# A change to a kernel

A Trainium2 kernel in raw Bass. Each change is traced through the code before it is run; then its result is given, and at the end why.

## The inputs

From the reference program:

~~~python
kernel_name = 'mk_rec_standalone_d1_rec_r8_f6aee1'
~~~

The reference program's inputs, by name, type and shape:

~~~text
r_items: int32 [1024, 50]
r_inputs: int32 [1024, 50]
r_alias_inputs: int32 [1024, 50]
L0_rec_item_features: float32 [12501, 128]
L0_rec_adj_row: int32 [150000]
L0_rec_adj_col: int32 [150000]
L0_rec_adj_val: float32 [150000]
L0_rec_emb: float32 [12501, 128]
L0_rec_w_1: float32 [256, 128]
L0_rec_w_2: float32 [128, 1]
L0_rec_glu1_w: float32 [128, 128]
L0_rec_glu1_b: float32 [128]
L0_rec_glu2_w: float32 [128, 128]
~~~

## The kernel

This version passes the check below. Parts that the changes do not touch are left out, as marked.

~~~python
from contextlib import ExitStack
import numpy as np
import concourse.bass as bass
from concourse import mybir
F32 = mybir.dt.float32
BF16 = mybir.dt.bfloat16
F16 = mybir.dt.float16
I32 = mybir.dt.int32
ALU = mybir.AluOpType
ACT = mybir.ActivationFunctionType
AX = mybir.AxisListType
P = 128
N, D = 12501, 128
E = 150000
EP = 125
EC = E // EP
R = 256
NB = -(-N // R)
NBLK = NB * R // P
FULL, LAST = N // P, N % P
GS = 8
SUB = 10
SC = GS * SUB
CHUNKS = [80, 160, 320, 320, 320]
assert sum(CHUNKS) == EC
W = 4
RING = 4
PW = 5
ROUND = W * RING
PTURN = PW * RING
CAPS = [-(-((EP * c + NB * (P - 1)) // P) // ROUND) * ROUND for c in CHUNKS]
CMAX, CAPMAX = max(CHUNKS), max(CAPS)
TILES = sum(CAPS)
TPAD = TILES + ROUND
TILE0 = [sum(CAPS[:k]) for k in range(len(CAPS) + 1)]
COL0 = [sum(CHUNKS[:k]) for k in range(len(CHUNKS) + 1)]
K = len(CHUNKS)
MID = CAPMAX // 2
LO = 11
COLBITS = 14
QT = -(-CAPMAX // P)
B, L = 1024, 50
ST = B // P
OBW = 512
OB = -(-N // OBW)
OG = 5
SG = 4
SGS = [(l, min(SG, L - l)) for l in range(0, L, SG)]
NG = len(SGS)
GL = 10
PIECES = 7
TR = NBLK // SG
W_K, EPS = 12.0, 1e-12
assert OB == 5 * OG and NBLK % PIECES == 0 and ST % 2 == 0
def sub_units(n):
    return n // SC
def build(nc, x, out):
    ctx = ExitStack()
    with ctx:
        def sb(name, shape, dt):
            return ctx.enter_context(nc.sbuf_tensor(name, shape, dt))
        def sem(name):
            return ctx.enter_context(nc.semaphore(name))
        WORDS = 48640
        arena = sb("arena", [P, WORDS], F32)
        top = [0]
        def view(words, shape, dt, at=None, parts=P):
            start = top[0] if at is None else at
            if at is None:
                top[0] += words
            assert start + words <= WORDS, (start, words)
            v = arena[0:parts, start:start + words]
            if dt is not F32:
                v = v.bitcast(dt)
            names = " ".join("abcd"[:len(shape)])
            sizes = {"abcd"[n]: s for n, s in enumerate(shape)}
            if len(shape) > 1:
                v = v.rearrange(f"p ({names}) -> p {names}", **sizes)
            return v
        ACCW = NBLK * D
        acc = view(ACCW, [ACCW], F32)[:, 0:NBLK * D]
        low = top[0]
        rows = view(EC, [EC], I32)
        cols = view(EC, [EC], I32)
        vals = view(EC, [EC], F32)
        lo, hi, v1, v2, v3, qf, tf, t0, t1, pk = (view(CMAX, [CMAX], F32 if n < 7 else I32) for n in range(10))
        r1 = view(CMAX, [CMAX], F32)
        binb = view(CMAX // 2, [CMAX], BF16)
        vb = view(CMAX // 2, [CMAX], BF16)
        oh = view(CMAX * NB // 2, [CMAX, NB], BF16)
        GMAX = CMAX // GS
        before = view(SC * NB // 2, [SUB, GS, NB], BF16)
        cnt_w = NB * GMAX
        cnt_at = top[0]
        top[0] += cnt_w
        inc_at = top[0]
        top[0] += cnt_w
        picked = view(2 * GS * NB, [2, GS, NB], F32)
        rst_at = top[0]
        oht = view(2 * PW * CAPMAX // 2, [2, PW, CAPMAX], BF16)
        ohq = view(2 * PW * P // 2, [2, PW, P], BF16)
        ohi = view(2 * PW * 2 * P // 2, [2, PW, 2 * P], F16)
        ohv = view(2 * PW * 3 * P // 2, [2, PW, 3 * P], BF16)
        high = top[0]
        idx_s = view(TPAD, [TPAD], I32)
        row_s = view(TPAD, [TPAD], F32)
        val_s = view(TPAD, [TPAD], F32)
        gath = view(RING * W * D, [RING, W, D], F32)
        hot = view(2 * W * R, [2, W, R], F32)
        total = view(ACCW, [ACCW], F32, at=low)
        seq = [view(L * D, [L, D], F32, at=a) for a in (0, low + ACCW)]
        stage = view(2 * OG * OBW, [2, OG * OBW], F32, at=L * D)
        nh_at = low + ACCW + L * D
        nh = view(L * P, [L * P], F32, at=nh_at)
        items_i, alias_i, inputs_i = (view(ST * L, [ST, L], I32, at=nh_at + n * ST * L) for n in range(3))
        wrap = view(ST * L, [ST, L], F32, at=nh_at + 3 * ST * L)
        top[0] = nh_at + L * P
        items_f = view(ST * L, [ST, L], F32)
        alias_f = view(ST * L, [ST, L], F32)
# ... lines 120 to 123 left out
        top[0] = high
# ... lines 125 to 153 left out
        iota_q = sb("iota_q", [P, P], BF16)
# ... lines 155 to 159 left out
        ones_b = sb("ones_b", [P, P], BF16)
        zero_b = sb("zero_b", [P, P], BF16)
        ones_f = sb("ones_f", [P, P], F32)
        def bank(name):
            return ctx.enter_context(nc.psum_tensor(name, [P, 512], F32))
        ps_idx, ps_val = bank("ps_idx"), bank("ps_val")
        ps_rank = [bank("ps_rank0"), bank("ps_rank1")]
        ps_app = [ctx.enter_context(nc.psum_tensor(f"ps_app{n}", [P, W, R], F32)) for n in range(2)]
        s_rows, s_cols, s_vals = sem("rows_in"), sem("cols_in"), sem("vals_in")
        s_const = sem("constants_made")
        s_cz = sem("constants_cleared")
        s_dve = sem("vector_step")
        s_oh = sem("bins_onehot")
        s_ct = sem("group_counts")
        s_ctc = sem("group_counts_copied")
        s_cum = sem("prefix_counts")
        s_binof = sem("bin_of_tile")
        s_row1 = sem("bin_row_turned")
        s_tab = sem("bin_table_stored")
        s_before = sem("before_in_group")
        s_rank = sem("ranks_summed")
        s_pick = sem("ranks_picked")
        s_pd = sem("perm_onehots")
        s_pa = sem("perm_values")
        s_pm = sem("perm_matmuls")
        s_pz = sem("perm_banks_done")
        s_ev = sem("perm_banks_read")
        s_idx = sem("indices_in_ring")
        s_g = [sem(f"gathered{n}") for n in range(RING)]
        s_hot = sem("rows_onehot")
        s_mm = sem("tile_products")
        s_add = sem("halves_added")
# ... lines 192 to 232 left out
        h1 = nc.dram_tensor("h1_rows", [NBLK * P, D], F32, kind="Internal").ap()
        comb = nc.dram_tensor("combined_rows", [NBLK * P, D], F32, kind="Internal").ap()
# ... lines 235 to 238 left out
        ps_score = [ps_app[1][:, 2 * n:2 * n + 2, :].rearrange("p a b -> p (a b)") for n in range(2)]
        def wait(eng, s, value):
            if not isinstance(value, int) or value > 0:
                eng.wait_ge(s, value)
        def session_steps(eng, step):
            step(0, 0, None)
            with eng.Fori(0, (ST - 2) // 2) as i:
                step(2 * i + 1, 1, (i, 0))
                step(2 * i + 2, 0, (i, 1))
            step(ST - 1, 1, ((ST - 2) // 2, 0))
        LASTC = ((ST - 1) // 2, 1)
        def score_block(c, j):
            i, par = c
            n = OB * par + j
            return n % 2, OB * i + n // 2 + 1, j * OBW, min(OBW, N - j * OBW)
        def evacuate_scores(eng, mine, c, j):
# ... lines 255 to 262 left out
            dst = stage[:, m % 2, (j % OG) * OBW:(j % OG) * OBW + w]
            scale = rsc[:, par:par + 1]
            if mine:
                ins = eng.activation(dst, ps_score[b][:, 0:w], ACT.Copy, scale=scale)
            else:
                ins = eng.tensor_scalar(dst, ps_score[b][:, 0:w], scale, None, ALU.mult)
            ins.then_inc(s_scev[b], 1)
        halves = [c // W for c in CAPS]
        units = [c // PW for c in CHUNKS]
        phases = halves + [TILES // W]
        idx_base = [sum(phases[:n]) + RING * n for n in range(K + 2)]
        hot_base = [sum(phases[:n]) + 2 * n for n in range(K + 2)]
        mm_base = [sum(phases[:n]) for n in range(K + 2)]
        unit_base = [sum(units[:n]) for n in range(K + 1)]
        subs = [c // SC for c in CHUNKS]
        sub_base = [sum(subs[:n]) for n in range(K + 1)]
        block = ctx.enter_context(nc.Block())
        def loop(eng, count, body, start=0):
            if count > start:
                with eng.Fori(start, count) as i:
                    body(i)
        def merged(eng, k, apply_turn, perm_turn):
            a = CAPS[k] // ROUND
            p = CHUNKS[k + 1] // PTURN if k + 1 < K else 0
            both = min(a, p)
            def two(i):
                for h in range(RING):
                    apply_turn(k, i, h)
                    perm_turn(k + 1, i, h)
            loop(eng, both, two)
            loop(eng, a, lambda i: [apply_turn(k, i, h) for h in range(RING)], both)
            loop(eng, p, lambda i: [perm_turn(k + 1, i, h) for h in range(RING)], both)
        @block.sync
        def _(sp):
            sp.dma_start(rows[0:EP, :], x["row"].rearrange("(p j) -> p j", p=EP)).then_inc(s_rows, 16)
            sp.dma_start(cols[0:EP, :], x["col"].rearrange("(p j) -> p j", p=EP)).then_inc(s_cols, 16)
            sp.dma_start(vals[0:EP, :], x["val"].rearrange("(p j) -> p j", p=EP)).then_inc(s_vals, 16)
            for t, src in ((w1a, x["w1"][0:P, :]), (w1b, x["w1"][P:2 * P, :]), (g1, x["g1"]), (g2, x["g2"]),
                           (pos, x["emb"][0:L, :]), (w2, x["w2"])):
                sp.dma_start(t[:], src).then_inc(s_w, 16)
            sp.dma_start(gb[:], x["gb"].rearrange("(p a) -> p a", a=1)).then_inc(s_w, 16)
            def load_table(dst, src, s):
                v = dst.rearrange("p (b d) -> p b d", d=D)
                sp.dma_start(v[:, 0:FULL, :], src[0:FULL * P, :].rearrange("(b p) d -> p b d", p=P)).then_inc(s, 16)
                sp.dma_start(v[0:LAST, FULL, :], src[FULL * P:N, :]).then_inc(s, 16)
            sp.wait_ge(s_sorted, 1)
            load_table(total, x["emb"], s_emb)
            for dst, src in ((items_i, "items"), (alias_i, "alias"), (inputs_i, "inputs")):
                sp.dma_start(dst, x[src].rearrange("(t p) l -> p t l", p=P)).then_inc(s_ids, 16)
            sp.wait_ge(s_h1, 1)
            sp.dma_start(h1.rearrange("(b p) d -> p b d", p=P),
                         acc.rearrange("p (b d) -> p b d", d=D)).then_inc(s_h1w, 16)
            sp.wait_ge(s_h1w, 16)
            sp.wait_ge(s_total, 1)
            load_table(acc, x["feat"], s_feat)
            comb_v = comb.rearrange("(b p) d -> p b d", p=P)
            for q in range(PIECES):
                w = NBLK // PIECES
                sp.wait_ge(s_comb, q + 1)
                sp.dma_start(comb_v[:, q * w:q * w + w, :],
                             acc[:, q * w * D:(q + 1) * w * D].rearrange("p (b d) -> p b d", d=D)).then_inc(s_combw, 16)
            sp.sem_inc(s_free, 2)
            def store_scores(c):
                i, par = c
                for q in range(OB // OG):
                    m = OG * par + q
                    j = q * OG + OG - 1
                    n = OB * par + j
                    sp.wait_ge(s_scev[0], OB * i + n // 2 + 1)
                    sp.sem_inc(s_staged, 1)
                    sp.wait_ge(s_scev[1], OB * i + (n + 1) // 2)
                    sp.sem_inc(s_staged, 1)
                    w = min(OG * OBW, N - q * OG * OBW)
                    sp.dma_start(out[bass.ds((2 * i + par) * P, P), q * OG * OBW:q * OG * OBW + w],
                                 stage[:, m % 2, 0:w]).then_inc(s_out[m % 2], 16)
                    sp.wait_ge(s_out[m % 2], 16 * (OG * i + m // 2 + 1))
                    sp.sem_inc(s_free, 1)
            with sp.Fori(0, ST // 2) as i:
                store_scores((i, 0))
                store_scores((i, 1))
        @block.gpsimd
        def _(pool):
            kw = dict(allow_small_or_imprecise_dtypes=True)
            pool.iota(iota_bin[:], [[1, NB]], base=0, channel_multiplier=0, **kw).then_inc(s_const, 1)
            pool.iota(iota_q[:], [[1, P]], base=0, channel_multiplier=0, **kw).then_inc(s_const, 1)
            pool.iota(iota_t[:], [[1, CAPMAX]], base=-MID, channel_multiplier=0, **kw).then_inc(s_const, 1)
            pool.iota(iota_r[:], [[1, R]], base=0, channel_multiplier=0, **kw).then_inc(s_const, 1)
            pool.iota(iota_tq[:], [[P, QT]], base=0, channel_multiplier=1, **kw).then_inc(s_const, 1)
            pool.memset(ones_b[:], 1.0).then_inc(s_cz, 1)
            pool.memset(ones_f[:], 1.0).then_inc(s_cz, 1)
            pool.memset(zero_b[:], 0.0).then_inc(s_cz, 1)
            pool.memset(ident[:], 0.0).then_inc(s_cz, 1)
            pool.wait_ge(s_cz, 4)
            pool.affine_select(out=ident[:], in_=ident[:], compare_op=ALU.not_equal, fill=1.0,
                               base=0, pattern=[[-1, P]], channel_multiplier=1).then_inc(s_const, 1)
            pool.affine_select(out=below[:], in_=ones_b[:], compare_op=ALU.is_ge, fill=0.0,
                               base=-1, pattern=[[1, P]], channel_multiplier=-1).then_inc(s_const, 1)
            for k in range(K + 1):
                table = x["emb"] if k < K else h1
                if k == K:
                    pool.wait_ge(s_h1w, 16)
                def turn(i):
                    for h in range(RING):
                        pool.wait_ge(s_idx, idx_base[k] + i * RING + h + 1)
                        pool.sem_inc(s_cz, 1)
                        for u in range(W):
                            n = h * W + u
                            pool.indirect_dma_start(
                                out=gath[:, h, u, :], out_offset=None, in_=table[:, :],
                                in_offset=bass.IndirectOffsetOnAxis(ap=iring[:, n:n + 1], axis=0),
                            ).then_inc(s_g[h], 16)
                loop(pool, phases[k] // RING, turn)
            pool.wait_ge(s_combw, 16 * PIECES)
            with pool.Fori(0, ST // 2) as i:
                for par in range(2):
                    pool.wait_ge(s_sidx, 2 * i + par + 1)
                    pool.sem_inc(s_cz, 1)
                    for l in range(L):
                        pool.indirect_dma_start(
                            out=seq[par][:, l, :], out_offset=None, in_=comb[:, :],
                            in_offset=bass.IndirectOffsetOnAxis(ap=idx50[:, par, l:l + 1], axis=0),
                        ).then_inc(s_seq[par][l // GL], 16)
        CONSTS = 7
        @block.vector
        def _(dve):
            steps = [0]
            def link(ins):
                steps[0] = steps[0] + 1
                ins.then_inc(s_dve, 1)
                dve.wait_ge(s_dve, steps[0])
            def counted_loop(count, per, body):
                start = steps[0]
                with dve.Fori(0, count) as i:
                    steps[0] = start + i * per
                    body(i)
                steps[0] = start + count * per
            def prep(k):
                c, at = CHUNKS[k], slice(COL0[k], COL0[k + 1])
                e = slice(0, EP)
                if k == 0:
                    dve.wait_ge(s_rows, 16)
                link(dve.tensor_scalar(t0[e, 0:c], rows[e, at], 8, None, ALU.arith_shift_right))
                dve.tensor_copy(binb[e, 0:c], t0[e, 0:c])
                link(dve.tensor_scalar(t1[e, 0:c], rows[e, at], R - 1, None, ALU.bitwise_and))
                if k == 0:
                    dve.wait_ge(s_cols, 16)
                link(dve.scalar_tensor_tensor(out=pk[e, 0:c], in0=t1[e, 0:c], scalar=float(1 << COLBITS),
                                              in1=cols[e, at], op0=ALU.mult, op1=ALU.add))
                link(dve.tensor_scalar(t0[e, 0:c], pk[e, 0:c], (1 << LO) - 1, None, ALU.bitwise_and))
                link(dve.tensor_scalar(t1[e, 0:c], pk[e, 0:c], LO, None, ALU.arith_shift_right))
                dve.tensor_scalar(lo[e, 0:c], t0[e, 0:c], 1.0 / 64, None, ALU.mult)
                dve.tensor_scalar(hi[e, 0:c], t1[e, 0:c], float(1 << LO) / 64, None, ALU.mult)
                if k == 0:
                    dve.wait_ge(s_vals, 16)
                link(dve.tensor_copy(vb[e, 0:c], vals[e, at]))
                dve.tensor_copy(v1[e, 0:c], vb[e, 0:c])
                link(dve.tensor_tensor(r1[e, 0:c], vals[e, at], vb[e, 0:c], ALU.subtract))
                link(dve.tensor_copy(vb[e, 0:c], r1[e, 0:c]))
                dve.tensor_copy(v2[e, 0:c], vb[e, 0:c])
                link(dve.tensor_tensor(v3[e, 0:c], r1[e, 0:c], vb[e, 0:c], ALU.subtract))
            def rank(k):
                c, e = CHUNKS[k], slice(0, EP)
                G = c // GS
                cnt = view(cnt_w, [cnt_w], F32, at=cnt_at)[:, 0:NB * G]
                inc = view(cnt_w, [cnt_w], F32, at=inc_at)[:, 0:NB * G]
                rst = view(cnt_w, [cnt_w], F32, at=rst_at)[:, 0:NB * G]
                cnt3, inc3, rst3 = (v.rearrange("p (b g) -> p b g", g=G) for v in (cnt, inc, rst))
                def onehot(i):
                    at = bass.ds(i * SC, SC)
                    dve.tensor_tensor(oh[e, at, :], binb[e, at].unsqueeze(2).to_broadcast([EP, SC, NB]),
                                      iota_bin[e, :].unsqueeze(1).to_broadcast([EP, SC, NB]),
                                      ALU.is_equal).then_inc(s_oh, 1)
                loop(dve, subs[k], onehot)
                link(dve.memset(rst, 1.0))
                link(dve.memset(rst3[:, :, 0:1], 0.0))
                dve.wait_ge(s_ctc, 1 + sub_base[k + 1])
                link(dve.tensor_tensor_scan(inc, rst, cnt, 0.0, ALU.mult, ALU.add))
                link(dve.tensor_scalar(tiles_i[:].unsqueeze(2), inc3[:, :, G - 1:G], float(P - 1), None, ALU.add))
                link(dve.tensor_scalar(tiles_i[:], tiles_i[:], 7, None, ALU.arith_shift_right))
                link(dve.tensor_copy(tiles_f[:], tiles_i[:]))
                link(dve.tensor_tensor_scan(tiles_inc[:], ones_f[:, 0:NB], tiles_f[:], 0.0, ALU.mult, ALU.add))
                link(dve.tensor_tensor(base[:], tiles_inc[:], tiles_f[:], ALU.subtract))
                link(dve.tensor_scalar(base[:], base[:], float(P), None, ALU.mult))
                link(dve.tensor_tensor(inc, inc, cnt, ALU.subtract))
                dve.tensor_tensor(cnt3, inc3, base[:].unsqueeze(2).to_broadcast([P, NB, G]),
                                  ALU.add).then_inc(s_cum, 1)
                link(dve.tensor_tensor(past[:], iota_tq[:].unsqueeze(2).to_broadcast([P, QT, NB - 1]),
                                       tiles_inc[:, 0:NB - 1].unsqueeze(1).to_broadcast([P, QT, NB - 1]),
                                       ALU.is_ge))
                link(dve.tensor_reduce(bin_of[:], past[:], AX.X, ALU.add))
                dve.tensor_scalar(bin_of[:], bin_of[:], float(R), None, ALU.mult).then_inc(s_binof, 1)
                dve.wait_ge(s_row1, k + 1)
                dve.tensor_copy(tab[0:1, TILE0[k]:TILE0[k + 1]], ps_rank[1][0:1, 0:CAPS[k]]).then_inc(s_tab, 1)
                link(dve.memset(before[e, :, 0, :], 0.0))
                def sub_batch(i):
                    for s in range(1, GS):
                        ins = dve.tensor_tensor(before[e, :, s, :], before[e, :, s - 1, :],
                                                oh[e, bass.ds(i * SC, SC), :].rearrange(
                                                    "p (g s) b -> p g s b", s=GS)[:, :, s - 1, :], ALU.add)
                        if s < GS - 1:
                            link(ins)
                    ins.then_inc(s_before, 1)
                    for g in range(SUB):
                        n = g % 2
                        dve.wait_ge(s_rank, sub_base[k] * SUB + i * SUB + g + 1)
                        ins = dve.tensor_tensor(
                            picked[e, n], ps_rank[n][e, 0:GS * NB].rearrange("p (s b) -> p s b", b=NB),
                            oh[e, bass.ds(i * SC + g * GS, GS), :], ALU.mult)
                        ins.then_inc(s_pick, 1)
                        dve.wait_ge(s_pick, 2 + sub_base[k] * SUB + i * SUB + g + 1)
                        dve.tensor_reduce(r1[e, bass.ds(i * SC + g * GS, GS)], picked[e, n], AX.X, ALU.add)
                counted_loop(subs[k], GS - 2, sub_batch)
                link(dve.memset(picked[0:1, 0, 0, 0:1], 0.0))
                link(dve.tensor_copy(pk[e, 0:c], r1[e, 0:c]))
                link(dve.tensor_scalar(t0[e, 0:c], pk[e, 0:c], 7, None, ALU.arith_shift_right))
                link(dve.tensor_scalar(t1[e, 0:c], pk[e, 0:c], P - 1, None, ALU.bitwise_and))
                dve.tensor_scalar(tf[e, 0:c], t0[e, 0:c], float(-MID), None, ALU.add)
                link(dve.tensor_copy(qf[e, 0:c], t1[e, 0:c]))
            def perm_turn(k, i, h):
                e, n, cap = slice(0, EP), h % 2, CAPS[k]
                dve.wait_ge(s_pm, unit_base[k] + i * RING + h + 1)
                for u in range(PW):
                    at = bass.ds(i * PTURN + h * PW + u, 1)
                    dve.tensor_scalar(ohq[e, n, u, :], iota_q[e, :], qf[e, at], None, ALU.is_equal)
                    dve.tensor_scalar(ohi[e, n, u, 0:P], iota_q[e, :], qf[e, at], lo[e, at],
                                      ALU.is_equal, ALU.mult)
                    dve.tensor_scalar(ohi[e, n, u, P:2 * P], iota_q[e, :], qf[e, at], hi[e, at],
                                      ALU.is_equal, ALU.mult)
                    ins = dve.tensor_scalar(oht[e, n, u, 0:cap], iota_t[e, 0:cap], tf[e, at], None,
                                            ALU.is_equal)
                ins.then_inc(s_pd, 1)
            def evacuate(k):
                cap, at = CAPS[k], slice(TILE0[k], TILE0[k + 1])
                dve.wait_ge(s_pz, k + 1)
                word = arena[:, cnt_at:cnt_at + cap].bitcast(I32)
                part = arena[:, inc_at:inc_at + cap].bitcast(I32)
                link(dve.tensor_scalar(word, ps_idx[:, 0:cap], 64.0, None, ALU.mult))
                link(dve.tensor_scalar(idx_s[:, at], word, (1 << COLBITS) - 1, None, ALU.bitwise_and))
                link(dve.tensor_scalar(part, word, COLBITS, None, ALU.arith_shift_right))
                link(dve.tensor_copy(row_s[:, at], part))
                link(dve.tensor_copy(val_s[:, at], ps_val[:, 0:cap]))
                link(dve.memset(picked[0:1, 0, 0, 0:1], 0.0))
                dve.sem_inc(s_ev, 1)
            def fill(t, h):
                dve.tensor_copy(iring[:, h * W:h * W + W], idx_s[:, bass.ds(t, W)]).then_inc(s_idx, 1)
            def make_hot(t, n, u):
                at = bass.ds(t, 1)
                return dve.tensor_scalar(hot[:, n, u, :], iota_r[:], row_s[:, at], val_s[:, at],
                                         ALU.is_equal, ALU.mult)
            def start_apply(k):
                first = TILE0[k] if k < K else 0
                if k:
                    dve.wait_ge(s_idx, idx_base[k])
                    dve.wait_ge(s_hot, hot_base[k])
                for h in range(RING):
                    fill(first + h * W, h)
                for n in range(2):
                    for u in range(W):
                        ins = make_hot(first + n * W + u, n, u)
                    ins.then_inc(s_hot, 1)
            regs = [[dve.alloc_register(f"bin_{h}_{u}") for u in range(W)] for h in range(RING)]
            def apply_turn(k, i, h):
# ... lines 525 to 529 left out
                offs = [dve.snap(r, min_val=0, max_val=(NB - 1) * R) for r in regs[h]]
                dve.wait_ge(s_mm, mm_base[k] + i * RING + h + 1)
                fill(t + ROUND, h)
                for u in range(W):
                    part = target(k)[:, bass.ds(offs[u], R)]
                    dve.wait_ge(s_acc, 1 + done + i * ROUND + h * W + u)
                    ins = dve.tensor_tensor(part, part, ps_app[n][:, u, :], ALU.add)
                    ins.then_inc(s_acc, 1)
                    last = make_hot(t + 2 * W + u, n, u)
                last.then_inc(s_hot, 1)
                dve.wait_ge(s_acc, 1 + done + i * ROUND + h * W + W)
                dve.sem_inc(s_add, 1)
            def target(k):
                return acc if k < K else total
            link(dve.memset(acc, 0.0))
            link(dve.memset(idx_s, 0))
            link(dve.memset(row_s, 0.0))
            link(dve.memset(val_s, 0.0))
            link(dve.memset(tab[:], 0))
            dve.sem_inc(s_acc, 1)
            dve.sem_inc(s_add, 2)
            dve.sem_inc(s_pick, 2)
            dve.wait_ge(s_const, CONSTS)
            prep(0)
            rank(0)
            loop(dve, CHUNKS[0] // PTURN, lambda i: [perm_turn(0, i, h) for h in range(RING)])
            evacuate(0)
            for k in range(K):
                start_apply(k)
                if k + 1 < K:
                    prep(k + 1)
                    rank(k + 1)
                else:
                    link(dve.memset(total[:, FULL * D:NBLK * D], 0.0))
                    dve.sem_inc(s_sorted, 1)
                merged(dve, k, apply_turn, perm_turn)
                if k + 1 < K:
                    evacuate(k + 1)
            dve.sem_inc(s_h1, 1)
            dve.wait_ge(s_emb, 32)
            dve.tensor_tensor(total, total, acc, ALU.add).then_inc(s_total, 1)
            dve.wait_ge(s_ids, 48)
            link(dve.tensor_copy(items_f, items_i))
            link(dve.tensor_scalar(wrap, items_f, 0.0, float(N), ALU.is_lt, ALU.mult))
            link(dve.tensor_tensor(items_f, items_f, wrap, ALU.add))
            link(dve.tensor_scalar(items_f, items_f, 0.0, float(N - 1), ALU.max, ALU.min))
            link(dve.tensor_copy(alias_f, alias_i))
# ... lines 577 to 583 left out
            def select(i):
                dve.wait_ge(s_sel, ST * i + 1)
                for t in range(ST):
                    dve.scalar_tensor_tensor(out=scrap[:, t, :], in0=iota_r[:, 0:L], scalar=alias_f[:, t, bass.ds(i, 1)],
                                             in1=items_f[:, t, :], op0=ALU.is_equal, op1=ALU.mult,
                                             accum_out=idx_f[:, t, bass.ds(i, 1)]).then_inc(s_sel, 1)
            loop(dve, L, lambda i: [select(i), [apply_turn(K, i, h) for h in range(RING)]])
            loop(dve, phases[K] // RING, lambda i: [apply_turn(K, i, h) for h in range(RING)], L)
            dve.wait_ge(s_sel, 1 + ST * L)
            dve.wait_ge(s_feat, 32)
            w = NBLK // PIECES * D
            for q in range(PIECES):
                at = slice(q * w, q * w + w)
                dve.scalar_tensor_tensor(out=acc[:, at], in0=total[:, at], scalar=1.0 / 3, in1=acc[:, at],
                                         op0=ALU.mult, op1=ALU.add).then_inc(s_comb, 1)
            def fill_session(t, par):
                dve.tensor_copy(idx50[:, par, :], idx_f[:, t, :] if isinstance(t, int) else
                                idx_f[:, bass.ds(t, 1), :].rearrange("p a l -> p (a l)")).then_inc(s_sidx, 1)
            fill_session(0, 0)
            dve.wait_ge(s_combw, 16 * PIECES)
# ... lines 604 to 608 left out
            total3 = total.rearrange("p (b d) -> p b d", d=D)
            def scale_rows(first, count, n, r):
                wait(dve, s_turned, r - 1)
                dve.tensor_tensor(turn_in[:, n, 0:count, :], total3[:, bass.ds(first, count), :],
                                  row_n[:, bass.ds(first, count)].unsqueeze(2).to_broadcast([P, count, D]),
                                  ALU.mult).then_inc(s_scaled, 1)
            scale_rows(0, SG, 0, 0)
            scale_rows(SG, SG, 1, 1)
            def scale_two(i):
                for n in range(2):
                    scale_rows(i * 2 * SG + n * SG, SG, n, 2 * i + n)
            loop(dve, TR // 2, scale_two, 1)
            scale_rows(TR * SG, NBLK - TR * SG, 0, TR)
            def session(t, par, c):
                for g, (l0, wl) in enumerate(SGS):
                    n = (par * NG + g) % 2
                    dve.wait_ge(s_tr, t * NG + g + 1)
                    wait(dve, s_m1, t * NG + g - 1)
                    dve.tensor_copy(seq_t[:, n, 0:wl * P], ps_turn[n][:, 0:wl * P]).then_inc(s_seqt, 1)
                    for l in range(l0, l0 + wl):
# ... lines 629 to 635 left out
                    if c:
                        for j in (2 * g, 2 * g + 1):
                            if j < OB:
                                evacuate_scores(dve, 0, c, j)
                wait(dve, s_ht, t)
                dve.tensor_scalar(hs_n, hs, cinv[:, bass.ds(t, 1)], None, ALU.mult).then_inc(s_hsn, 1)
                dve.wait_ge(s_bt, t * NG + NG)
                link(dve.tensor_tensor(beta, ps_beta, mask[:, bass.ds(t, 1), :].rearrange("p a l -> p (a l)"), ALU.mult))
# ... lines 644 to 659 left out
                dve.sem_inc(s_rsc, 1)
            per = 2 * L + 1 + 3
            first = steps[0]
            def step(t, par, c):
                steps[0] = first + t * per
                session(t, par, c)
            session_steps(dve, step)
            steps[0] = first + ST * per
            for j in range(OB):
                evacuate_scores(dve, 0, LASTC, j)
        @block.tensor
        def _(pe):
            pe.wait_ge(s_const, CONSTS)
            pe.sem_inc(s_pm, 2)
            pe.wait_ge(s_w, 16 * 7)
            pe.transpose(ps_app[0][:, 0, 0:P], g1[:], ident[:])
            pe.transpose(ps_app[0][:, 0, P:2 * P], g2[:], ident[:])
            pe.transpose(ps_app[0][:, 1, 0:L], pos[:], ident[0:L, 0:L]).then_inc(s_wt, 1)
            pe.wait_ge(s_wtc, 3)
            pe.matmul(ps_app[0][:, 1, L:2 * L], w1a[:], pos_t[:], start=True, stop=True).then_inc(s_wt, 1)
            pe.wait_ge(s_wtc, 4)
            def rank(k):
                c = CHUNKS[k]
                G = c // GS
                cnt3 = view(cnt_w, [cnt_w], F32, at=cnt_at)[:, 0:NB * G].rearrange("p (b g) -> p b g", g=G)
                pe.wait_ge(s_pick, 2 + sub_base[k] * SUB)
                def counts(i):
                    pe.wait_ge(s_oh, sub_base[k] + i + 1)
                    pe.wait_ge(s_ctc, 1 + sub_base[k] + i)
                    o = oh[0:EP, bass.ds(i * SC, SC), :].rearrange("p (g s) b -> p g s b", s=GS)
                    for s in range(GS):
                        ins = pe.matmul(ps_rank[0][:, 0:SUB * NB], ones_b[0:EP, :], o[:, :, s, :],
                                        start=(s == 0), stop=(s == GS - 1))
                    ins.then_inc(s_ct, 1)
                loop(pe, subs[k], counts)
                pe.wait_ge(s_binof, k + 1)
                for q in range(-(-CAPS[k] // P)):
                    w = min(P, CAPS[k] - q * P)
                    ins = pe.matmul(ps_rank[1][0:1, q * P:q * P + w], bin_of[:, q:q + 1], ident[:, 0:w],
                                    start=True, stop=True)
                ins.then_inc(s_row1, 1)
                pe.wait_ge(s_cum, k + 1)
                pe.wait_ge(s_tab, k + 1)
                def sub_batch(i):
                    pe.wait_ge(s_before, sub_base[k] + i + 1)
                    for g in range(SUB):
                        n = g % 2
                        pe.wait_ge(s_pick, sub_base[k] * SUB + i * SUB + g + 1)
                        dst = ps_rank[n][0:EP, 0:GS * NB]
                        pe.matmul(dst, below[0:EP, 0:EP], oh[0:EP, bass.ds(i * SC + g * GS, GS), :],
                                  start=True, stop=False)
                        pe.matmul(dst, ones_b[0:EP, 0:EP], before[0:EP, g, :, :], start=False, stop=False)
                        cum = cnt3[0:1, :, bass.ds(i * SUB + g, 1)].rearrange("p b g -> p g b")
                        pe.matmul(dst, ones_f[0:1, 0:EP], cum.to_broadcast([1, GS, NB]),
                                  start=False, stop=True).then_inc(s_rank, 1)
                loop(pe, subs[k], sub_batch)
            def open_banks(k):
                if k:
                    pe.wait_ge(s_ev, k)
                for b in (ps_idx, ps_val):
                    pe.matmul(b[:, 0:CAPS[k]], zero_b[:, :], iota_t[:, 0:CAPS[k]], start=True, stop=False,
                              skip_group_check=True)
            def perm_turn(k, i, h):
                n, cap = h % 2, CAPS[k]
                pe.wait_ge(s_pa, unit_base[k] + i * RING + h + 1)
                for u in range(PW):
                    o = oht[0:EP, n, u, 0:cap]
                    for m in range(2):
                        pe.matmul(ps_idx[:, 0:cap], ohi[0:EP, n, u, m * P:m * P + P], o,
                                  start=False, stop=False, skip_group_check=True)
                    for m in range(3):
                        ins = pe.matmul(ps_val[:, 0:cap], ohv[0:EP, n, u, m * P:m * P + P], o,
                                        start=False, stop=False, skip_group_check=True)
                ins.then_inc(s_pm, 1)
            def close_banks(k):
                for b in (ps_idx, ps_val):
                    ins = pe.matmul(b[:, 0:CAPS[k]], zero_b[:, :], iota_t[:, 0:CAPS[k]], start=False, stop=True,
                                    skip_group_check=True)
                ins.then_inc(s_pz, 1)
            def apply_turn(k, i, h):
                n = h % 2
                used = mm_base[k] // RING * 64
                pe.wait_ge(s_hot, hot_base[k] + i * RING + h + 1)
                pe.wait_ge(s_g[h], used + i * 64 + 64)
                pe.wait_ge(s_add, mm_base[k] + i * RING + h + 1)
                for u in range(W):
                    for r in range(R // P):
                        ins = pe.matmul(ps_app[n][:, u, r * P:r * P + P], hot[:, n, u, r * P:r * P + P],
                                        gath[:, h, u, :], start=True, stop=True)
                ins.then_inc(s_mm, 1)
# ... lines 750 to 760 left out
            loop(pe, phases[K] // RING, lambda i: [apply_turn(K, i, h) for h in range(RING)])
            def turn_rows(count, n, r):
                pe.wait_ge(s_scaled, r + 1)
                wait(pe, s_norm, r - 1)
                for b in range(count):
                    ins = pe.transpose(ps_turn[n][:, b * P:b * P + P], turn_in[:, n, b, :], ident[:])
                ins.then_inc(s_turned, 1)
# ... lines 768 to 772 left out
            def scores(c, j):
                i, par = c
                b, n, at, w = score_block(c, j)
                if j == 0:
                    pe.wait_ge(s_sstc, 2 * i + par + 1)
                wait(pe, s_scev[b], n - 1)
                pe.matmul(ps_score[b][:, 0:w], sess_t[:, par, :], total[:, at:at + w],
                          start=True, stop=True).then_inc(s_sc[b], 1)
            def session(t, par, c):
                half = t // 2 if isinstance(t, int) else c[0] + (1 - par)
                def hidden(g):
                    l0, wl = SGS[g]
                    pe.wait_ge(s_seqt, t * NG + g + 1)
                    wait(pe, s_psm, t * 2 * NG + g - 1)
                    pe.matmul(ps_hid[g % 2][:, 0:wl * P], w1b[:], seq_t[:, (par * NG + g) % 2, 0:wl * P],
                              start=True, stop=True).then_inc(s_m1, 1)
                for g, (l0, wl) in enumerate(SGS):
                    n = (par * NG + g) % 2
                    wait(pe, s_seqt, t * NG + g - 1)
                    for l in range(l0, l0 + wl):
                        if l % GL == 0:
# ... lines 794 to 806 left out
                def gates(g):
                    l0, wl = SGS[g]
                    pe.wait_ge(s_psm, t * 2 * NG + NG + g + 1)
                    n = (par * NG + g) % 2
                    for l in range(l0, l0 + wl):
                        ins = pe.matmul(ps_beta[:, l:l + 1], gate[:, n, (l - l0) * P:(l - l0 + 1) * P], w2[:],
                                        start=True, stop=True)
                    ins.then_inc(s_bt, 1)
                for g, (l0, wl) in enumerate(SGS):
                    use = NG + g
                    pe.wait_ge(s_psm, t * 2 * NG + max(g + 1, use - 1))
                    dst = ps_hid[use % 2][:, 0:wl * P]
                    pe.matmul(dst, g1_t[:], nh[:, l0 * P:(l0 + wl) * P], start=True, stop=False)
# ... lines 820 to 830 left out
        def _(act):
            act.sem_inc(s_ctc, 1)
            def counts(k):
                G = CHUNKS[k] // GS
                cnt3 = view(cnt_w, [cnt_w], F32, at=cnt_at)[:, 0:NB * G].rearrange("p (b g) -> p b g", g=G)
                def copy(i):
                    act.wait_ge(s_ct, sub_base[k] + i + 1)
                    act.activation(cnt3[:, :, bass.ds(i * SUB, SUB)],
                                   ps_rank[0][:, 0:SUB * NB].rearrange("p (g b) -> p b g", b=NB),
                                   ACT.Copy).then_inc(s_ctc, 1)
                loop(act, subs[k], copy)
            def perm_turn(k, i, h):
                n, e = h % 2, slice(0, EP)
                act.wait_ge(s_pd, unit_base[k] + i * RING + h + 1)
                for u in range(PW):
                    at = bass.ds(i * PTURN + h * PW + u, 1)
                    for m, v in enumerate((v1, v2, v3)):
                        ins = act.activation(ohv[e, n, u, m * P:m * P + P], ohq[e, n, u, :], ACT.Copy,
                                             scale=v[e, at])
                ins.then_inc(s_pa, 1)
            act.wait_ge(s_wt, 1)
            act.activation(g1_t[:], ps_app[0][:, 0, 0:P], ACT.Copy).then_inc(s_wtc, 1)
            act.activation(g2_t[:], ps_app[0][:, 0, P:2 * P], ACT.Copy).then_inc(s_wtc, 1)
            act.activation(pos_t[:], ps_app[0][:, 1, 0:L], ACT.Copy).then_inc(s_wtc, 1)
            act.wait_ge(s_wt, 2)
            act.activation(pos_w[:], ps_app[0][:, 1, L:2 * L], ACT.Copy).then_inc(s_wtc, 1)
            for k in range(K):
                counts(k)
                loop(act, CHUNKS[k] // PTURN, lambda i: [perm_turn(k, i, h) for h in range(RING)])
            act.wait_ge(s_comb, PIECES)
            total3 = total.rearrange("p (b d) -> p b d", d=D)
            act.sem_inc(s_rss, 1)
            def squares(i):
                act.wait_ge(s_rss, i + 1)
                act.activation(square, total3[:, bass.ds(i, 1), :].rearrange("p a d -> p (a d)"), ACT.Square,
                               accum_out=row_ss[:, bass.ds(i, 1)]).then_inc(s_rss, 1)
            loop(act, NBLK, squares)
            act.wait_ge(s_rss, NBLK + 1)
            act.activation(row_n[:], row_ss[:], ACT.Sqrt).then_inc(s_rroot, 1)
            def place(first, count, n, r):
                act.wait_ge(s_turned, r + 1)
                act.activation(total[:, bass.ds(first * P, count * P)], ps_turn[n][:, 0:count * P],
                               ACT.Copy).then_inc(s_norm, 1)
            loop(act, TR // 2, lambda i: [place(i * 2 * SG + n * SG, SG, n, 2 * i + n) for n in range(2)])
            place(TR * SG, NBLK - TR * SG, 0, TR)
            def session(t, par, c):
# ... lines 877 to 886 left out
                act.wait_ge(s_ht, t + 1)
                act.activation(hs_t, ps_mean, ACT.Copy).then_inc(s_htc, 1)
                for g, (l0, wl) in enumerate(SGS):
                    act.wait_ge(s_z, t * NG + g + 1)
                    wait(act, s_bt, t * NG + g - 1)
                    act.activation(gate[:, (par * NG + g) % 2, 0:wl * P], ps_hid[(NG + g) % 2][:, 0:wl * P],
                                   ACT.Sigmoid, bias=gb[:]).then_inc(s_psm, 1)
                act.wait_ge(s_sst, t + 1)
                act.activation(sess_t[:, par, :], ps_sess, ACT.Copy).then_inc(s_sstc, 1)
                act.wait_ge(s_ss, t + 1)
                act.activation(root[:, par:par + 1], ss[:, par:par + 1], ACT.Sqrt).then_inc(s_root, 1)
# ... lines 898 to 900 left out
_INS = {"items": "r_items", "inputs": "r_inputs", "alias": "r_alias_inputs", "feat": "L0_rec_item_features",
        "row": "L0_rec_adj_row", "col": "L0_rec_adj_col", "val": "L0_rec_adj_val", "emb": "L0_rec_emb",
        "w1": "L0_rec_w_1", "w2": "L0_rec_w_2", "g1": "L0_rec_glu1_w", "gb": "L0_rec_glu1_b", "g2": "L0_rec_glu2_w"}
def kernel(**inputs):
# ... lines 905 to 908 left out
    for name, full in _INS.items():
        a = np.ascontiguousarray(inputs[full])
        arrays[f"in_{name}"] = a
        x[name] = nc.dram_tensor(f"in_{name}", a.shape, mybir.dt.from_np(a.dtype), kind="ExternalInput").ap()
    out = nc.dram_tensor("scores", (B, N), F32, kind="ExternalOutput").ap()
# ... lines 914 to 917 left out
~~~

## The check

Each version is built for the chip and then run in the instruction-level simulator with its race detector on. The run must end, and the outputs must be finite and agree with the reference within bounds. A version can fail by a data race, a semaphore race, a deadlock, NaN or inf, wrong values, a read of memory that it has not written, or a refusal by the build. The simulator fills memory that was never written with NaN and refuses most reads of bytes that still belong to an earlier tile.

## Change 1, to the kernel above

~~~diff
--- before.py
+++ after.py
@@ -52,8 +52,6 @@
 TR = NBLK // SG
 W_K, EPS = 12.0, 1e-12
 assert OB == 5 * OG and NBLK % PIECES == 0 and ST % 2 == 0
-def sub_units(n):
-    return n // SC
 def build(nc, x, out):
     ctx = ExitStack()
     with ctx:
@@ -83,13 +81,13 @@
         rows = view(EC, [EC], I32)
         cols = view(EC, [EC], I32)
         vals = view(EC, [EC], F32)
-        lo, hi, v1, v2, v3, qf, tf, t0, t1, pk = (view(CMAX, [CMAX], F32 if n < 7 else I32) for n in range(10))
+        CPAD = CMAX + PW
+        lo, hi, v1, v2, v3, qf, tf, t0, t1, pk = (view(CPAD, [CPAD], F32 if n < 7 else I32) for n in range(10))
         r1 = view(CMAX, [CMAX], F32)
         binb = view(CMAX // 2, [CMAX], BF16)
         vb = view(CMAX // 2, [CMAX], BF16)
         oh = view(CMAX * NB // 2, [CMAX, NB], BF16)
         GMAX = CMAX // GS
-        before = view(SC * NB // 2, [SUB, GS, NB], BF16)
         cnt_w = NB * GMAX
         cnt_at = top[0]
         top[0] += cnt_w
@@ -101,7 +99,7 @@
         ohq = view(2 * PW * P // 2, [2, PW, P], BF16)
         ohi = view(2 * PW * 2 * P // 2, [2, PW, 2 * P], F16)
         ohv = view(2 * PW * 3 * P // 2, [2, PW, 3 * P], BF16)
-        high = top[0]
+        high = top[0] = max(top[0], low + ACCW + 2 * L * P + (5 * ST + 1) * L)
         idx_s = view(TPAD, [TPAD], I32)
         row_s = view(TPAD, [TPAD], F32)
         val_s = view(TPAD, [TPAD], F32)
@@ -176,7 +174,6 @@
         s_binof = sem("bin_of_tile")
         s_row1 = sem("bin_row_turned")
         s_tab = sem("bin_table_stored")
-        s_before = sem("before_in_group")
         s_rank = sem("ranks_summed")
         s_pick = sem("ranks_picked")
         s_pd = sem("perm_onehots")
@@ -274,6 +271,7 @@
         hot_base = [sum(phases[:n]) + 2 * n for n in range(K + 2)]
         mm_base = [sum(phases[:n]) for n in range(K + 2)]
         unit_base = [sum(units[:n]) for n in range(K + 1)]
+        made_base = [b + n for n, b in enumerate(unit_base)]
         subs = [c // SC for c in CHUNKS]
         sub_base = [sum(subs[:n]) for n in range(K + 1)]
         block = ctx.enter_context(nc.Block())
@@ -390,12 +388,6 @@
                 steps[0] = steps[0] + 1
                 ins.then_inc(s_dve, 1)
                 dve.wait_ge(s_dve, steps[0])
-            def counted_loop(count, per, body):
-                start = steps[0]
-                with dve.Fori(0, count) as i:
-                    steps[0] = start + i * per
-                    body(i)
-                steps[0] = start + count * per
             def prep(k):
                 c, at = CHUNKS[k], slice(COL0[k], COL0[k + 1])
                 e = slice(0, EP)
@@ -453,15 +445,7 @@
                 dve.tensor_scalar(bin_of[:], bin_of[:], float(R), None, ALU.mult).then_inc(s_binof, 1)
                 dve.wait_ge(s_row1, k + 1)
                 dve.tensor_copy(tab[0:1, TILE0[k]:TILE0[k + 1]], ps_rank[1][0:1, 0:CAPS[k]]).then_inc(s_tab, 1)
-                link(dve.memset(before[e, :, 0, :], 0.0))
                 def sub_batch(i):
-                    for s in range(1, GS):
-                        ins = dve.tensor_tensor(before[e, :, s, :], before[e, :, s - 1, :],
-                                                oh[e, bass.ds(i * SC, SC), :].rearrange(
-                                                    "p (g s) b -> p g s b", s=GS)[:, :, s - 1, :], ALU.add)
-                        if s < GS - 1:
-                            link(ins)
-                    ins.then_inc(s_before, 1)
                     for g in range(SUB):
                         n = g % 2
                         dve.wait_ge(s_rank, sub_base[k] * SUB + i * SUB + g + 1)
@@ -471,26 +455,29 @@
                         ins.then_inc(s_pick, 1)
                         dve.wait_ge(s_pick, 2 + sub_base[k] * SUB + i * SUB + g + 1)
                         dve.tensor_reduce(r1[e, bass.ds(i * SC + g * GS, GS)], picked[e, n], AX.X, ALU.add)
-                counted_loop(subs[k], GS - 2, sub_batch)
+                loop(dve, subs[k], sub_batch)
                 link(dve.memset(picked[0:1, 0, 0, 0:1], 0.0))
                 link(dve.tensor_copy(pk[e, 0:c], r1[e, 0:c]))
                 link(dve.tensor_scalar(t0[e, 0:c], pk[e, 0:c], 7, None, ALU.arith_shift_right))
                 link(dve.tensor_scalar(t1[e, 0:c], pk[e, 0:c], P - 1, None, ALU.bitwise_and))
                 dve.tensor_scalar(tf[e, 0:c], t0[e, 0:c], float(-MID), None, ALU.add)
                 link(dve.tensor_copy(qf[e, 0:c], t1[e, 0:c]))
-            def perm_turn(k, i, h):
-                e, n, cap = slice(0, EP), h % 2, CAPS[k]
-                dve.wait_ge(s_pm, unit_base[k] + i * RING + h + 1)
+            def make_unit(at0, n, cap):
+                e = slice(0, EP)
                 for u in range(PW):
-                    at = bass.ds(i * PTURN + h * PW + u, 1)
+                    at = bass.ds(at0 + u, 1)
                     dve.tensor_scalar(ohq[e, n, u, :], iota_q[e, :], qf[e, at], None, ALU.is_equal)
                     dve.tensor_scalar(ohi[e, n, u, 0:P], iota_q[e, :], qf[e, at], lo[e, at],
-                                      ALU.is_equal, ALU.mult)
-                    dve.tensor_scalar(ohi[e, n, u, P:2 * P], iota_q[e, :], qf[e, at], hi[e, at],
                                       ALU.is_equal, ALU.mult)
                     ins = dve.tensor_scalar(oht[e, n, u, 0:cap], iota_t[e, 0:cap], tf[e, at], None,
                                             ALU.is_equal)
                 ins.then_inc(s_pd, 1)
+            def start_perm(k):
+                wait(dve, s_pd, made_base[k])
+                make_unit(0, 0, CAPS[k])
+            def perm_turn(k, i, h):
+                dve.wait_ge(s_pm, unit_base[k] + i * RING + h + 1)
+                make_unit(i * PTURN + (h + 1) * PW, 1 - h % 2, CAPS[k])
             def evacuate(k):
                 cap, at = CAPS[k], slice(TILE0[k], TILE0[k + 1])
                 dve.wait_ge(s_pz, k + 1)
@@ -541,6 +528,8 @@
                 dve.sem_inc(s_add, 1)
             def target(k):
                 return acc if k < K else total
+            for v in (lo, qf, tf):
+                link(dve.memset(v[0:EP, :], 0.0))
             link(dve.memset(acc, 0.0))
             link(dve.memset(idx_s, 0))
             link(dve.memset(row_s, 0.0))
@@ -552,6 +541,7 @@
             dve.wait_ge(s_const, CONSTS)
             prep(0)
             rank(0)
+            start_perm(0)
             loop(dve, CHUNKS[0] // PTURN, lambda i: [perm_turn(0, i, h) for h in range(RING)])
             evacuate(0)
             for k in range(K):
@@ -559,6 +549,7 @@
                 if k + 1 < K:
                     prep(k + 1)
                     rank(k + 1)
+                    start_perm(k + 1)
                 else:
                     link(dve.memset(total[:, FULL * D:NBLK * D], 0.0))
                     dve.sem_inc(s_sorted, 1)
@@ -670,7 +661,7 @@
         @block.tensor
         def _(pe):
             pe.wait_ge(s_const, CONSTS)
-            pe.sem_inc(s_pm, 2)
+            pe.sem_inc(s_pm, 1)
             pe.wait_ge(s_w, 16 * 7)
             pe.transpose(ps_app[0][:, 0, 0:P], g1[:], ident[:])
             pe.transpose(ps_app[0][:, 0, P:2 * P], g2[:], ident[:])
@@ -701,14 +692,16 @@
                 pe.wait_ge(s_cum, k + 1)
                 pe.wait_ge(s_tab, k + 1)
                 def sub_batch(i):
-                    pe.wait_ge(s_before, sub_base[k] + i + 1)
                     for g in range(SUB):
                         n = g % 2
                         pe.wait_ge(s_pick, sub_base[k] * SUB + i * SUB + g + 1)
                         dst = ps_rank[n][0:EP, 0:GS * NB]
                         pe.matmul(dst, below[0:EP, 0:EP], oh[0:EP, bass.ds(i * SC + g * GS, GS), :],
                                   start=True, stop=False)
-                        pe.matmul(dst, ones_b[0:EP, 0:EP], before[0:EP, g, :, :], start=False, stop=False)
+                        for s in range(GS - 1):
+                            col = oh[0:EP, bass.ds(i * SC + g * GS + s, 1), :]
+                            pe.matmul(ps_rank[n][0:EP, (s + 1) * NB:GS * NB], ones_b[0:EP, 0:EP],
+                                      col.to_broadcast([EP, GS - 1 - s, NB]), start=False, stop=False)
                         cum = cnt3[0:1, :, bass.ds(i * SUB + g, 1)].rearrange("p b g -> p g b")
                         pe.matmul(dst, ones_f[0:1, 0:EP], cum.to_broadcast([1, GS, NB]),
                                   start=False, stop=True).then_inc(s_rank, 1)
@@ -841,9 +834,10 @@
                 loop(act, subs[k], copy)
             def perm_turn(k, i, h):
                 n, e = h % 2, slice(0, EP)
-                act.wait_ge(s_pd, unit_base[k] + i * RING + h + 1)
+                act.wait_ge(s_pd, made_base[k] + i * RING + h + 1)
                 for u in range(PW):
                     at = bass.ds(i * PTURN + h * PW + u, 1)
+                    act.activation(ohi[e, n, u, P:2 * P], ohq[e, n, u, :], ACT.Copy, scale=hi[e, at])
                     for m, v in enumerate((v1, v2, v3)):
                         ins = act.activation(ohv[e, n, u, m * P:m * P + P], ohq[e, n, u, :], ACT.Copy,
                                              scale=v[e, at])
~~~

### Trace

1. The hunks in the diff's order.
 - `sub_units` is removed.
 - Ten chunk buffers grow from 320 to `CPAD` = 325 columns, and `before` goes from the arena.
 - `high` becomes a `max` with the session region's end.
 - `s_before` goes, and `made_base` is added.
 - `counted_loop` goes. DVE `rank` loses the `before` additions, and `loop` replaces the counted loop.
 - DVE `perm_turn` becomes `make_unit`, `start_perm` and a turn that builds one unit ahead. The `hi` half of `ohi` leaves DVE.
 - Three memsets are added (`lo`, `qf`, `tf`), plus two `start_perm` calls.
 - PE preloads `s_pm` with 1 instead of 2.
 - PE `sub_batch` replaces the `before` product by seven broadcast products into `ps_rank[n]`.
 - ACT waits on `made_base` and writes `ohi[..., P:2 * P]`.

2. Arena space. NB = 49, NBLK = 98, ACCW = 12544.
 - (125·320 + 49·127)/128 rounds up to 362, then to CAPMAX = 368. CAPS = 128, 208, 368, 368, 368, so TILES = 1440 and TPAD = 1456.
 - The sort region is 12544 + 3600 + 3250 + 320 + 160 + 160 + 7840 + 3920 + 784 + 1840 + 640 + 1280 + 1920 = 38258 words.
 - The second `max` term is 12544 + 12544 + 12800 + 41·50 = 39938, so high = 39938. The old value was 38258 + 1960 − 50 = 40168.
 - The printed tail is 3·1456 + 2048 + 2048 = 8464. The top is 48402 of 48640 words, 952 bytes short of the limit per partition and below the old 48632.

3. Do session views now run over `idx_s` at `high`? `nh_at` = 12544 + 12544 + 6400 = 31488, and `top[0] = nh_at + L * P` = 37888. `items_f` and `alias_f` reach 38688. Lines 120 to 123 are left out. The new term leaves room for three more `ST * L` views and one of `L`, ending at 39938. No printed line contradicts that.

4. Alignment. Views after `pk` move by 50 words, and later ones by other whole-word amounts. Every start is still a whole 4-byte word, so the element-size start rule on the Trainium skill's SBUF page holds for bf16, fp16 and fp32.

5. Do the seven matmuls give the old counts? The old `before[g, s]` was the sum of `oh` columns i·80 + g·8 + s' for s' < s, multiplied by ones. Now s' = 0 adds its column into slots 1..7 (output columns 49..391, 343 wide, from `[EP, 7, NB]`). s' = 3 adds into slots 4..7 (196 columns). s' = 6 adds into slot 7 (49 columns, broadcast 1). Slot s therefore receives columns 0..s−1, the same sum, in fp32.

6. Does the partial-width accumulation survive the written bits? `start=True` covers all of `dst`, 392 columns in one bank, and sets its bits. The seven products have `start=False` and name a subset of those columns, so they add. `cum` then adds over all 392. On the Trainium skill's PSUM page, a matmul without `first_mm` adds element by element where the bit is set. ps_rank[0] and ps_rank[1] are separate `[P, 512]` fp32 tensors of one bank each, so no second group clears these bits. The broadcast moving operand has the same form as `cum.to_broadcast([1, GS, NB])`, and 2-D output against 3-D moving data already occurs with `dst`. How a group check treats a sub-range cannot be settled from the code.

7. Which orderings went with `s_before`? PE needs four things before `sub_batch`.
 - `oh`: `counts` waits `s_oh` through `sub_base[k] + i + 1` for every i.
 - The counts: `pe.wait_ge(s_cum, k + 1)`. DVE increments it after its `s_ctc` wait, so ACT's read of ps_rank[0] is over too.
 - ps_rank[1]: `pe.wait_ge(s_tab, k + 1)`.
 - Bank reuse: `s_pick`, preloaded with 2, is awaited at x + 1, so pick x − 2 has been read.
 
 In the other direction, DVE overwrites `oh` in the next phase only after waiting for the last `s_rank`. That increment sits on the last matmul, and matmuls complete in program order. The removed wait was needed only for `before`.

8. DVE `sub_batch` without its links. Each `picked` write is followed by `dve.wait_ge(s_pick, 2 + ... + g + 1)` before the reduce reads it. At the turn boundary g = 0 rewrites picked[0], last read by the reduce at g = 8. The multiply at g = 9 was queued behind that reduce and awaited, and the DVE queue is strict FIFO. After the loop, the linked memset precedes the read of `r1`. No `link` remains inside this Fori, so `steps[0]` needs no per-trip count.

9. `s_pm` with preload 1. Turn j waits `unit_base[k] + j + 1`, which means units 0..j−1 are done. It builds unit j+1 into buffer (j+1) mod 2, last used by unit j−1.
 - j = 0: the value is already 1 + unit_base[k], and unit 1 goes to buffer 1.
 - j = 7 (i = 1, h = 3): `1 - h % 2` = 0, unit 8, columns 40..44; units through 6 are done, and unit 6 used buffer 0.
 - Last turn of chunk 0 (j = 15): an extra unit 16 in buffer 0; unit 14 is done.
 
 ACT's reads of that buffer are over as well, because PE waited `s_pa` before completing it.

10. Extra unit reads. For c = 80 it reads columns 80..84, and for c = 320 columns 320..324; the buffers have 325. Who wrote them? `link(dve.memset(v[0:EP, :], 0.0))` for `lo`, `qf` and `tf`, exactly the three that `make_unit` reads. `hi`, `v1`, `v2` and `v3` are read only by ACT for real columns below c.

11. `s_pd` accounting. Units per phase are 16, 32, 64, 64, 64, and each phase adds one extra. made_base = 0, 17, 50, 115, 180, 245. ACT waits `made_base[1] + 1` = 18 for the first unit of chunk 1, after the 17 increments of chunk 0, so the extra cannot stand in for it. At its middle unit j = 16 it waits 34, the increment of that unit. `start_perm(1)` waits 17, already issued by the same engine.

12. Can `start_perm` or the extra collide with `rst`, which covers `oht` (1840 words) and 120 words of `ohq`? `evacuate(k)` waits `s_pz`, so PE and ACT are finished with both. The extra unit then precedes linked `evacuate` and `prep` instructions on the FIFO DVE before `rank(k + 1)` clears `rst`. `start_perm` follows the linked scan and the linked `qf` copy. The final extra is over before `s_sorted`, which releases the table load into `total`.

13. Could the reordered start deadlock? DVE issues unit 0 before `merged`, with no wait on PE. ACT runs `counts(k)`, then takes unit 0; PE takes it through `s_pa`; turn 1 then needs unit 0 done. Each wait points to an earlier instruction.

14. ACT's new write. Input is bf16 0 or 1, scale is an fp32 `[EP, 1]` operand, output is fp16. `hi` is t1·32, where the packed value has 22 bits, so t1 ≤ 2047 and hi ≤ 65504, finite and exact in fp16. DVE writes `0:P`, ACT writes `P:2 * P`: disjoint bytes. PE waits `s_pa`, incremented on ACT's later v3 copy, and ACT itself followed `s_pd`, so both halves are ready. `prep(k + 1)` rewrites `hi` only after `s_pz`.

15. Weighing. No certain fault was met. The riskiest new access is the sub-range accumulation into `ps_rank[n]`, closed by the full-width `start=True` matmul before it. The look-ahead unit is closed by the memsets and the preload of 1. What remains is the unseen views of lines 120 to 123 and a group check on the sub-range products. The forecast is that the version passes.

Verdict before the run: it passes the check (chance of passing: 88 in 100).

### Result

The version passed the check.

## Why change 1 passed

A near version read memory that it had not written, or went out of bounds:

~~~text
RuntimeError: Attempt to read data for sbuf tensor arena (id: 6) accessed memory that's uninitialized
~~~

From that version to this one:

~~~diff
--- before.py
+++ after.py
@@ -530,5 +530,5 @@
                 return acc if k < K else total
             for v in (lo, qf, tf):
-                link(dve.memset(v[0:EP, CMAX:CPAD], 0.0))
+                link(dve.memset(v[0:EP, :], 0.0))
             link(dve.memset(acc, 0.0))
             link(dve.memset(idx_s, 0))
~~~

The most fragile place is the unit that DVE builds one ahead. `make_unit(i * PTURN + (h + 1) * PW, 1 - h % 2, CAPS[k])` on a chunk's last turn reads five columns past the chunk. In chunk 0 (c = 80), `i` = 3 and `h` = 3 give 60 + 20 = 80, so columns 80..84 of `qf`, `lo` and `tf` are read. `prep(0)` and `rank(0)` write only `0:c`, so 80..84 have no writer except the initial memset.

The near version cleared `v[0:EP, CMAX:CPAD]`, columns 320..324, which covers only the tail of the 320-column chunks. The message names the tensor `arena` and "uninitialized"; it names no instruction, so the read by chunk 0's last look-ahead is the likely one. Columns 160..164 would be the next such case, in chunk 1 (not run). `memset(v[0:EP, :], 0.0)` writes all 325 columns, and the run passes.

The rule, which the task's check states and the message enforces, is that bytes must be written before they are read. The values do not matter: no ACT or PE turn consumes the extra unit, `start_perm` builds unit 0 of the next chunk into buffer 0, and `made_base[k] + i * RING + h + 1` counts past the extra increment.

The trace in hindsight. Step 10 decided it: it found columns 80..84 and tied all three operands of `make_unit` to the full-width memset. Recounted: 38258, 39938 and 48402 words, 952 bytes free; `made_base` 0, 17, 50, 115, 180, 245; `hi` at most 65504. Step 3 rested on lines 120 to 123, which are left out, and step 6 left the group check on partial-width accumulation open. The pass settles both doubts for the build and the simulator, and shows that no fault was met there; it settles nothing about a chip. Step 15 ranked the accumulation as riskiest, while the near version broke at the look-ahead, which it named second.

To carry over. When a producer is moved one unit ahead, compute the columns that its extra last unit reads for every chunk size, the smallest included, and find who wrote them; padding beyond the largest chunk does not cover the shorter ones.
